# A change to a kernel

A Trainium2 kernel in raw Bass. Each change is traced through the code before it is run; then its result is given, and at the end why.

## The inputs

From the reference program:

~~~python
kernel_name = 'mk_gnn_preln_d4_gnn_r32_9aa2c1'
~~~

The reference program's inputs, by name, type and shape:

~~~text
x: float32 [3125, 256]
src: int32 [50000]
dst: int32 [50000]
edge_attr_5: float32 [50000, 5]
edge_weight: float32 [50000]
L0_gnn_edge_rep: float32 [6250, 256]
L0_gnn_W1: float32 [512, 256]
L0_gnn_g1: float32 [256]
L0_gnn_b1: float32 [256]
L0_gnn_W2a: float32 [256, 512]
L0_gnn_g2a: float32 [512]
L0_gnn_b2a: float32 [512]
L0_gnn_W2b: float32 [512, 256]
L0_gnn_g2b: float32 [256]
L0_gnn_b2b: float32 [256]
L0_gnn_epsilon: float32 []
L1_gnn_lin0_w: float32 [256, 256]
L1_gnn_lin0_b: float32 [256]
L1_gnn_conv_w: float32 [3, 256, 256]
L2_gnn_weight: float32 [256, 256]
L2_gnn_attn_l: float32 [4, 64]
L2_gnn_attn_r: float32 [4, 64]
L3_gnn_W1: float32 [256, 256]
L3_gnn_b1: float32 [256]
L3_gnn_W2: float32 [256, 256]
L3_gnn_b2: float32 [256]
L3_gnn_wa1: float32 [256]
L3_gnn_ba1: float32 [1]
L3_gnn_wa2: float32 [256]
L3_gnn_ba2: float32 [1]
~~~

## The kernel

This version passes the check below. Parts that the changes do not touch are left out, as marked.

~~~python
from contextlib import ExitStack
import concourse.bass as bass
from concourse import mybir
ALU = mybir.AluOpType
ACT = mybir.ActivationFunctionType
F32 = mybir.dt.float32
F32R = mybir.dt.float32r
BF16 = mybir.dt.bfloat16
F16 = mybir.dt.float16
U8 = mybir.dt.uint8
I32 = mybir.dt.int32
AX_X = mybir.AxisListType.X
P = 128
N = 3125
E = 50000
H = 256
NT = -(-N // P)
NP = NT * P
LAST = N - (NT - 1) * P
BLK = 448
NB = -(-N // BLK)
LD = NB * BLK
JH = H // P
NG = 7
NCH = 392
GRP = NCH // NG
NE = -(-E // P)
ROWS_E = E // P
LAST_E = E - ROWS_E * P
NBAT = NCH // 8
KS = 416
NPASS = KS // 8
KQ = KS // 2
PAT = 17152
assert GRP * NG == NCH and NBAT * 8 == NCH and NPASS * 8 == KS and (NCH * P + NT * (P - 1)) // P <= KS
BN_EPS = 1e-5
SPARE = NP * LD
TINY = 1e-20
HEADS = 4
OC = H // HEADS
# ... lines 41 to 44 left out
RING = 6
# ... lines 46 to 53 left out
LG = 5
# ... lines 55 to 59 left out
FRONT_BANKS = (0, 4, 5, 6, 7)
SORT_G = EARLY + -(-NBAT // 3)
LEFT = (GRP - SORT_G) * NG
# ... lines 63 to 74 stand in the diff
assert MID_W == PAIR_0 * 2 * NG and GRP % 2 == 0
class Signal:
    def __init__(self, sem):
        self.sem, self.n, self.extra = sem, 0, 0
    def on(self, ins, by=1):
        ins.then_inc(self.sem, by)
        self.n += by
        return self.n + self.extra
def wait(eng, sem, value):
    if isinstance(value, int) and value <= 0:
        return
    eng.wait_ge(sem, value)
# ... lines 87 to 130 left out
def gnn_kernel(nc, x, src, dst, edge_weight, edge_rep, W1, g1, b1, W2a, g2a, b2a, W2b, g2b, b2b,
# ... lines 132 to 145 left out
    with ExitStack() as ctx:
        def sb(name, shape, dt=F32):
            return ctx.enter_context(nc.sbuf_tensor(name, shape, dt))
        def sem(name):
            return ctx.enter_context(nc.semaphore(name))
# ... lines 151 to 157 stand in the diff
        tab_x = nc.dram_tensor("tab_x", (NP, XE), F32).ap()
        tab_l = nc.dram_tensor("tab_l", (NP, HEADS), F32).ap()
        counts_rows = counts[0:SPARE].rearrange("(r c) o -> r (c o)", c=LD)
        weights_rows = weights[0:SPARE].rearrange("(r c) o -> r (c o)", c=LD)
        W_ = NT * H
        reg_at = -(-nc.sbuf_base // 32) * 32
        reg = sb("reg", [P, 6 * W_])
        def rounded(name, at, n):
            return nc.alloc_sbuf_tensor_at(name, [P, n], F32R, offset=reg_at + 4 * at)
        def typed(name, at, n, dt):
            return nc.alloc_sbuf_tensor_at(name, [P, n], dt, offset=at)
        def view(at, *dims):
            n = 1
            for d in dims:
                n *= d
            v = reg[:, at:at + n]
            if len(dims) == 1:
                return v
            if len(dims) == 2:
                return v.rearrange("p (a b) -> p a b", a=dims[0])
            return v.rearrange("p (a b c) -> p a b c", a=dims[0], b=dims[1])
        RA, RB, RC, RD, RE, RF = (k * W_ for k in range(6))
        x_nat = view(RA, NT, H)
        g_nat = view(RB, NT, H)
# ... lines 182 to 186 left out
        zeros = ring_t[:, 0:BLK]
# ... lines 188 to 209 left out
        en, en_odd = view(RD, NT, H), view(RB, NT, H)
        F0 = RE
        unit_at = F0
        unit_hot = [typed(f"unit_hot{k}", reg_at + 4 * unit_at + 2 * k * 8 * P, 8 * P, BF16) for k in range(2)]
        at = F0 + 8 * P
        hot_s = [typed(f"hot_s{k}", reg_at + 4 * at + 2 * k * BLK, KS, BF16) for k in range(8)]; at += 4 * BLK
        hot_l = [typed(f"hot_l{k}", reg_at + 4 * at + 4 * k * P, 2 * P, BF16) for k in range(8)]; at += 8 * P
        lane, slot = view(at, NCH), view(at + NCH, NCH); at += 2 * NCH
        int_a, int_b = view(at, NCH).bitcast(I32), view(at + NCH, NCH).bitcast(I32); at += 2 * NCH
        mean_row = view(at, H); at += H
# ... lines 220 to 243 stand in the diff
        rows_at = (tuple(RF + DR + k * UW for k in range(ROWS)),) * 4 + (
            (RF + LD, RF + LD + UW, RD + ROWS * UW, RD + (ROWS + 1) * UW),)
        assert DR + ROWS * UW <= W_ and LD + 2 * UW <= W_ and (ROWS + 2) * UW <= W_
        supT, x0T, dinv_row = view(RD, JH, NP), view(RE, JH, NP), view(RF, DR)
        gT2 = view(RF, JH, NP)
        xt_nat, xt_edge = view(RD, NT, XW), view(RD + NT * XW, NT, XE)
# ... lines 250 to 275 left out
        t_hi, t_nlo, t_w, t_cell, t_c, t_wc, vals_c, pay1 = [table(k) for k in range(8)]
        dist = [dist0, pay1[:, 0:P]]
        cw4 = typed("cw4", wts_at + 4 * 8 * NCH, 4 * NCH, BF16)[:, :].rearrange("p (c f) -> p c f", f=4)
        assert 10 * NCH <= CONV
        ix_w = wts[:, CONV:CONV + NCH].bitcast(I32)
        vals_w = wts[:, CONV + NCH:CONV + 2 * NCH]
        ix_c = wts[:, CONV + 2 * NCH:CONV + 3 * NCH].bitcast(I32)
# ... lines 283 to 288 stand in the diff
        after_p = sb("after_p", [P, P])
        steps = sb("steps", [P, KS], F16)
        absg, nb_row = sb("absg", [P, H]), sb("nb_row", [P, H])
        tile_ix = sb("tile_ix", [P, KS], I32)
        consts = sb("consts", [P, 16])
        my_row, spare, k_col, t_col, neg_a = (
            consts[:, 0:1], consts[:, 1:1 + NG], consts[:, 8:12], consts[:, 12:16], sb("neg_a", [P, JH]))
# ... lines 296 to 304 left out
        sc = sb("sc", [P, 4, NT])
        dinv = sb("dinv", [P, NT])
        a2 = sb("a2", [P, NT])
        epsc = sb("epsc", [P, 4])
        i_src, i_dst = base_i, tot[:, :].bitcast(I32)
        el = sb("el", [P, NT, HEADS])
        al = sb("al", [P, NT, HEADS])
        am = sb("am", [P, 2, NT])
        cnt = am[:, 1, :]
# ... lines 314 to 322 stand in the diff
        memset_done, consts_ready, raw_ready, x_loaded, er_loaded, w_loaded, w1_loaded = names(
            "memset_done", "consts_ready", "raw_ready", "x_loaded", "er_loaded", "w_loaded", "w1_loaded")
        g_loaded, w1_signed, zeroed_c, zeroed_w, conv_loaded = names(
            "g_loaded", "w1_signed", "zeroed_c", "zeroed_w", "conv_loaded")
# ... lines 327 to 329 left out
        centred, tables_stored, cells_ready_cp, cells_stored, raw_cvt = names(
            "centred", "tables_stored", "cells_ready_cp", "cells_stored", "raw_cvt")
        totals_ready, scanned, tables_ready = names("totals_ready", "scanned", "tables_ready")
        hot_ready, sorted_n, low_ready, dist_ready, hw_ready, deg_done = names(
# ... lines 334 to 336 left out
        pair_loaded = [sem(f"pair_loaded{k}") for k in range(2)]
        pair_tested, pair_tot, pair_ready = names("pair_tested", "pair_tot", "pair_ready")
        r_loaded = [sem(f"r_loaded{k}") for k in range(2)]
        count_added, weight_added, pool_go = names("count_added", "weight_added", "pool_go")
        tile_col, tile_row, tile_ready = names("tile_col", "tile_row", "tile_ready")
        s_low_ready, s_ix_ready, low_T, low_copied, low_stored = names(
# ... lines 343 to 352 stand in the diff
        ring_used, att_sig, att_mul = sem("ring_used"), sem("att_sig"), sem("att_mul")
        rows_high, rows_low = sem("rows_high"), sem("rows_low")
        lhs_in, lhs_high, lhs_low = sem("lhs_in"), sem("lhs_high"), sem("lhs_low")
        bnn_var, bnn_std, bnn_scale, bnn_relu = sem("bnn_var"), sem("bnn_std"), sem("bnn_scale"), sem("bnn_relu")
        sup_tail = sem("sup_tail")
        gat_w_ready, xt_stored, gi_ready, gat_loaded, l_stored, x_plus = names(
            "gat_w_ready", "xt_stored", "gi_ready", "gat_loaded", "l_stored", "x_plus")
        edge_l = [sem(f"edge_l{s}") for s in range(NSPLIT)]
        edge_x = [sem(f"edge_x{s}") for s in range(NSPLIT)]
        gi_cleared = sem("gi_cleared")
        exp_in, exp_out = sem("exp_in"), sem("exp_out")
        late_rows, xi_ready, xj_ready, out_t, stored = names("late_rows", "xi_ready", "xj_ready", "out_t", "stored")
        tail0, x_added = sem("tail0"), sem("x_added")
        def nat(d, rows=NP):
            return d[0:(NT - 1) * P].rearrange("(t p) c -> p t c", p=P)
# ... lines 368 to 373 left out
        def bcast(v, n):
            return v.unsqueeze(2).to_broadcast([v.shape[0], v.shape[1], n])
        def empty_bank(eng, g, also=()):
            eng.wait_ge(filled, g + 1)
# ... lines 378 to 383 stand in the diff
        def unit(q):
            return q // PU, q % PU // GU, q % GU // 2, q % 2
# ... lines 386 to 395 left out
        def lhs_split(pi, part):
            return lhs_r[lhs_at[pi][part]][:, :].rearrange("p (t c) -> p t c", c=H)
# ... lines 398 to 403 left out
        def high_rows(q):
# ... lines 405 to 415 left out
            else:
                nc.scalar.activation(high, ring[q % RING][:, 0:w], ACT.Identity,
                                     scale=dinv[:, t:t + 1]).then_inc(rows_high, 1)
        def low_rows(q):
            pi, _, t, _ = unit(q)
            w = unit_width(q)
            rows, high, low = ring[q % RING][:, 0:w], rows_split(pi, q)[:, 0:w].bitcast(F32), low_part(q)[:, 0:w]
# ... lines 423 to 426 left out
            else:
                nc.vector.scalar_tensor_tensor(low, rows, dinv[:, t:t + 1], high, ALU.mult,
                                               ALU.subtract).then_inc(rows_low, 1)
# ... lines 430 to 438 left out
        def _(sp):
            sp.wait_ge(memset_done, 1)
            full = 3 * P * P
            for raw, dram in ((raw_dst, dst), (raw_src, src), (raw_w, edge_weight)):
                sp.dma_start(raw[:, 0:3, :], dram[0:full].rearrange("(b p e) -> p b e", p=P, e=P)).then_inc(raw_ready, 16)
                sp.dma_start(raw[0:ROWS_E - 3 * P, 3, :], dram[full:ROWS_E * P].rearrange("(p e) -> p e", e=P)).then_inc(raw_ready, 16)
# ... lines 445 to 455 stand in the diff
                    sp.dma_start(rows[t * P:(t + 1) * P].rearrange("r (a b) -> r a b", a=NB), wide).then_inc(zeroed, 16)
                sp.dma_start(flat[SPARE:SPARE + n * P].rearrange("(a p) o -> p (a o)", p=P), zeros[:, 0:n]).then_inc(zeroed, 16)
            sp.wait_ge(low_copied, 1)
            sp.dma_start(low_rows_d[0:3 * P].rearrange("(b p) e -> p b e", p=P),
                         low_sb[:, 0:3 * P].rearrange("p (b e) -> p b e", e=P)).then_inc(low_stored, 16)
            sp.dma_start(low_rows_d[3 * P:KS], low_sb[4 * P - KS:P, 3 * P:4 * P]).then_inc(low_stored, 16)
            sp.wait_ge(low_stored, 32)
            def load_cells(g):
                sp.wait_ge(same_ready, cells_free(g))
                k, _ = cells_slot(g)
                sp.dma_start(cells_b[k], cells[g * NG:(g + 1) * NG].rearrange("a e -> (a e)").unsqueeze(0).to_broadcast([P, NG * P])).then_inc(r_loaded[k], 16)
            def load_low(i):
                if i >= 2:
                    sp.wait_ge(oT_ready, i - 1)
                sp.dma_start(dr[i % 2][:, :], low_rows_d[8 * i:8 * i + 8].rearrange("a e -> (a e)").unsqueeze(0).to_broadcast([P, 8 * P])).then_inc(dr_loaded[i % 2], 16)
            def store_z(s):
# ... lines 472 to 478 stand in the diff
                if i + 2 < NPASS:
                    load_low(i + 2)
                store_z(2 * i)
                store_z(2 * i + 1)
                for q in range(4 * i, 4 * i + 4):
                    if TESTED.get(q, GRP) + 2 < GRP:
# ... lines 485 to 491 stand in the diff
                sp.dma_start(cells_b[i % 2], cells[g * NG:(g + 1) * NG].rearrange("a e -> (a e)").unsqueeze(0).to_broadcast([P, NG * P])).then_inc(pair_loaded[i % 2], 16)
            sp.wait_ge(same_ready, NG * GRP)
# ... lines 494 to 501 stand in the diff
            def load_unit(q):
                pi, gi, t, h = unit(q)
# ... lines 504 to 509 left out
            def stream(pi):
                if pi == 1:
                    sp.wait_ge(weight_added, 16 * NE)
# ... lines 513 to 560 left out
        def _(pool):
# ... lines 562 to 575 left out
            def add_count(k):
                if k % NG == 0:
                    pool.wait_ge(cells_ready, k // NG + 1)
                    wait(pool, count_added, 16 * k)
# ... lines 580 to 582 left out
            def add_weight(k):
                if k < MID_W and k % NG == 0:
                    pool.wait_ge(cells_ready, k // NG + 1)
                    wait(pool, weight_added, 16 * k)
# ... lines 587 to 590 left out
                    pool.sem_inc(pool_go, 1)
                pool.indirect_dma_start(weights, bass.IndirectOffsetOnAxis(ap=ix_w[:, k:k + 1], axis=0),
# ... lines 593 to 599 stand in the diff
            done_c = done_w = 0
            def add_counts(n):
                nonlocal done_c
                for k in range(done_c, min(NE, done_c + n)):
                    add_count(k)
                done_c = min(NE, done_c + n)
# ... lines 606 to 611 left out
            add_counts(W_FROM)
            pool.wait_ge(zeroed_w, 16 * (NT + 1))
            while done_c < C_FIRST:
                add_counts(NG)
# ... lines 616 to 626 stand in the diff
                add_counts(NG)
                add_weights(W_MID[k % len(W_MID)])
            assert done_w == MID_W
            add_weights(NE)
            pool.memset(i_src[:, :], N).then_inc(gi_cleared, 1)
            pool.memset(i_dst[:, :], N).then_inc(gi_cleared, 1)
            pool.wait_ge(gi_cleared, 2)
            full = (NT - 1) * P
            for ix, dram in ((i_src, src), (i_dst, dst)):
                pool.dma_start(ix[:, 0:NT - 1], dram[0:full].rearrange("(t p) -> p t", p=P)).then_inc(gi_ready, 16)
                pool.dma_start(ix[0:LAST, NT - 1:NT], dram[full:N].unsqueeze(1)).then_inc(gi_ready, 16)
            pool.wait_ge(gi_ready, 64)
            pool.wait_ge(l_stored, 16)
            for s in range(NSPLIT):
                for t in range(s * LG, (s + 1) * LG):
                    pool.indirect_dma_start(el[:, t, :], None, tab_l,
                                            bass.IndirectOffsetOnAxis(ap=i_src[:, t:t + 1], axis=0)).then_inc(edge_l[s], 16)
# ... lines 644 to 651 left out
        def _(act):
# ... lines 653 to 655 left out
            def layernorm(k, before=lambda q: None, stage=None, dest=None):
                def apply(q):
                    act.wait_ge(ln_scale, k * (NT // LG) + q + 1)
                    for t in range(q * LG, (q + 1) * LG):
                        act.activation(g_nat[:, t, :], x_nat[:, t, :], ACT.Relu, bias=sc[:, 3, t:t + 1],
                                       scale=sc[:, 2, t:t + 1]).then_inc(ln_out, 1)
# ... lines 662 to 707 left out
            def load_cells(g):
                wait(act, same_ready, cells_free(g))
                k, _ = cells_slot(g)
                act.dma_start(cells_b[k], cells[g * NG:(g + 1) * NG].rearrange("a e -> (a e)").unsqueeze(0).to_broadcast([P, NG * P])).then_inc(r_loaded[k], 16)
# ... lines 712 to 722 left out
            load_cells(2)
            copy_pairs("P", g_nat)
# ... lines 725 to 733 stand in the diff
                for c in range(8 * i, 8 * i + 8):
                    wait(act, sorted_n, c - 7)
                    h, u = hot_l[c % 8], unit_hot[i % 2][:, c % 8 * P:(c % 8 + 1) * P]
                    act.activation(h[:, 0:P], u, ACT.Copy, scale=pay1[:, c:c + 1])
                    act.activation(h[:, P:2 * P], u, ACT.Copy, scale=pay2[:, c:c + 1]).then_inc(lanes_ready, 1)
                if i % 3 == 0:
                    load_cells(EARLY + i // 3 + 2)
                if i == 30:
                    act.wait_ge(centred, 2)
                    act.wait_ge(tables_stored, 16 * 4)
# ... lines 744 to 759 stand in the diff
            def high_lhs(pi, s, dest, got):
                act.wait_ge(lhs_in, lhs_step(pi, s))
                act.activation(dest, got, ACT.Copy).then_inc(lhs_high, 1)
            def high_step(pi, s):
                ts = slice(s * LG, (s + 1) * LG)
                got = en if pi == 0 else view(lhs_at[pi][1], NT, H)
# ... lines 766 to 773 left out
            for stage, dest, nj in (("h2", h2T, 2 * JH), ("h3", h3T, JH)):
                if stage == "h3":
                    act.wait_ge(filled, number["h2", (2 * JH - 1, NB - 1)] + 1)
                for j in range(nj):
# ... lines 778 to 784 left out
                    for b in range(NB):
                        act.activation(dest[:, j, b * BLK:(b + 1) * BLK], dest[:, j, b * BLK:(b + 1) * BLK], ACT.Relu,
                                       bias=sc[:, 3, j:j + 1], scale=sc[:, 2, j:j + 1]).then_inc(bnn_relu, 1)
# ... lines 788 to 791 left out
            for j in range(JH):
                for b in range(NB):
                    bank = empty_bank(act, number["x0", (j, b)])
                    emptied(act.activation(x0T[:, j, b * BLK:(b + 1) * BLK], bank[:, 0:BLK], ACT.Relu,
                                           bias=vec[:, V0["lin0_b"] + j:V0["lin0_b"] + j + 1]))
# ... lines 797 to 815 left out
            for j in range(JH):
                for b in range(NB):
                    bank = empty_bank(act, number["xi", (j, b)])
                    emptied(act.activation(xiT[:, j, b * BLK:(b + 1) * BLK], bank[:, 0:BLK], ACT.Identity,
                                           bias=vec[:, V0["ab1"] + j:V0["ab1"] + j + 1]))
            for b in range(NB):
                bank = empty_bank(act, number["a1", (b,)])
                emptied(act.activation(a1row[:, b * BLK:(b + 1) * BLK], bank[:, 0:BLK], ACT.Identity,
                                       bias=epsc[:, 1:2]))
# ... lines 825 to 841 left out
        def _(pe):
# ... lines 843 to 987 left out
            for b, o in enumerate((0, P, 2 * P, KS - P)):
                m = pe.transpose(ps[6][:, b * P:(b + 1) * P], s_low[:, o:o + P], ident[:, :])
            m.then_inc(low_T, 1)
            pe.wait_ge(tile_ready, 1)
            pe.wait_ge(low_copied, 1)
# ... lines 993 to 998 stand in the diff
                    pe.wait_ge(z_ready, q - 1)
                if q % 4 == 0:
# ... lines 1001 to 1010 stand in the diff
                pe.wait_ge(low_ready, c + 1)
                pe.matmul(deg_bank[:, 0:2 * NT], low[c % 4], hw[c // 8 % 2][:, c % 8, :], start=(c == 0), stop=(c == NCH - 1),
                          skip_group_check=True).then_inc(deg_done, 1)
# ... lines 1014 to 1037 stand in the diff
                for q in range(4 * i, 4 * i + 4):
                    wait(pe, en_added, 2 * (q - 3))
                    for k in (2 * q, 2 * q + 1):
# ... lines 1041 to 1046 stand in the diff
                for y in range(NG):
                    for k in range(NG):
                        o = (k * NG + y) * P
                        m = pe.matmul(pair_bank_w[i % 2][:, 4 * y:4 * y + 4], cross[i % 2][:, o:o + P],
                                      cw4[:, (2 * (PAIR_0 + i) + 1) * NG + k, :], start=(k == 0), stop=(k == NG - 1),
                                      skip_group_check=True)
# ... lines 1053 to 1102 left out
        def _(v):
            step = Signal(ctx.enter_context(nc.semaphore("dve_step")))
            loop_signals = [step]
            def do(ins):
                v.wait_ge(step.sem, step.on(ins))
# ... lines 1108 to 1141 left out
            def max_zero(t):
                return v.tensor_scalar(t, t, 0.0, None, ALU.max)
# ... lines 1144 to 1193 left out
            def group_cells(g):
                v.wait_ge(same_tot, g + 1)
                gs = slice(g * NG, (g + 1) * NG)
                got = tot_bank[:, 0:4 * NG].rearrange("p (k f) -> p k f", f=4)
# ... lines 1198 to 1208 left out
            for t in range(NT):
                wait(v, totals_ready, t - 1)
                v.tensor_scalar(masks[:, t % 2 * NCH:(t % 2 + 1) * NCH], t_hi, float(t), None, ALU.is_equal, ALU.add,
                                accum_out=tot[:, t:t + 1]).then_inc(totals_ready, 1)
            do(v.tensor_copy(cols_ps, cols[:, :]))
# ... lines 1214 to 1220 stand in the diff
            do(v.tensor_scalar(sign, sign, 2.0, -1.0, ALU.mult, ALU.add))
            do(v.tensor_tensor(absg[:, :], absg[:, :], sign, ALU.mult))
            v.wait_ge(w1_loaded, 16)
            v.tensor_tensor(w1[:, :, :], w1[:, :, :], sign.unsqueeze(1).to_broadcast([P, 2 * JH, H]), ALU.mult).then_inc(w1_signed, 1)
# ... lines 1225 to 1245 left out
            for t in range(NT):
# ... lines 1247 to 1251 left out
                last = v.copy_predicated(pos, mask_t, scan[t % 2])
# ... lines 1253 to 1261 left out
            def centre(k, nat_t):
                bank = empty_bank(v, number["mean", (k,)])
                v.tensor_scalar(mean_row, bank[:, 0:H], 1.0 / N, None, ALU.mult).then_inc(drained_v, 1)
                after(number["mean", (k,)])
                v.tensor_tensor(nat_t, nat_t, mean_row.unsqueeze(1).to_broadcast([P, NT, H]), ALU.subtract).then_inc(centred, 1)
                v.wait_ge(centred, k + 1)
            def one_hots(i):
                wait(v, lanes_ready, 8 * (i - 1))
                v.tensor_tensor(unit_hot[i % 2][:, :].rearrange("p (k e) -> p k e", k=8), cols_ps.unsqueeze(1).to_broadcast([P, 8, P]),
                                bcast(lane[:, 8 * i:8 * i + 8], P), ALU.is_equal).then_inc(unit_ready, 1)
                for c in range(8 * i, 8 * i + 8):
                    wait(v, sorted_n, c - 7)
# ... lines 1274 to 1279 stand in the diff
                wait(v, deg_done, 8 * (i - 1))
                cs, h = slice(8 * i, 8 * i + 8), hw[i % 2]
                do(v.tensor_tensor(h[:, :, NT:2 * NT], cols_ps[:, 0:NT].unsqueeze(1).to_broadcast([P, 8, NT]), bcast(t_hi[:, cs], NT),
                                   ALU.is_equal))
                v.tensor_tensor(h[:, :, 0:NT], h[:, :, NT:2 * NT], bcast(t_w[:, cs], NT), ALU.mult).then_inc(hw_ready, 1)
            for i in range(NBAT):
# ... lines 1286 to 1288 left out
                if i == 33:
                    v.wait_ge(q_high_ready, 1)
                    v.tensor_tensor(q_low[:, :], q_nat.rearrange("p t c -> p (t c)"), lhs_r[RB][:, :].bitcast(F32), ALU.subtract).then_inc(q_ready, 1)
# ... lines 1292 to 1297 left out
            v.wait_ge(sorted_n, NCH)
# ... lines 1299 to 1303 left out
            v.tensor_scalar(s_low, sort_bank[1][:, 0:KS], -1.0, None, ALU.add).then_inc(s_low_ready, 1)
            v.wait_ge(tile_row, 1)
            v.tensor_copy(tile_ix[0:1, :], ps[7][0:1, 0:KS]).then_inc(tile_ready, 1)
            v.wait_ge(low_T, 1)
            v.tensor_copy(low_sb[:, :], ps[6][:, :]).then_inc(low_copied, 1)
            v.wait_ge(zeroed_c, 16 * (NT + 1))
            v.wait_ge(zeroed_w, 16 * (NT + 1))
            def destination_T(i):
# ... lines 1312 to 1382 stand in the diff
                                ALU.is_equal).then_inc(hotd_ready, 1)
            def messages(i):
                v.wait_ge(z_loaded[i % 3], 16 * (i // 3 + 1))
# ... lines 1386 to 1396 stand in the diff
                    v.wait_ge(m_sum, q + 1)
                    wait(v, en_added, k - 1)
                    at_t = (en, en_odd)[k % 2][:, bass.ds(tiles[k % 8], 1), :]
# ... lines 1400 to 1405 stand in the diff
                for k in range(NG):
                    c = (2 * (PAIR_0 + i) + 1) * NG + k
# ... lines 1408 to 1410 left out
            def pair_cells(i):
# ... lines 1412 to 1414 left out
                got = pair_bank_w[i % 2][:, 0:4 * NG].rearrange("p (k f) -> p k f", f=4)
# ... lines 1416 to 1439 left out
            def edge_new(s):
                for t in range(s * LG, (s + 1) * LG):
                    last = v.scalar_tensor_tensor(en[:, t, :], nb_row[:, :], cnt[:, t:t + 1], en[:, t, :], ALU.mult, ALU.subtract)
# ... lines 1443 to 1464 left out
            for r, (stage, src_T, nj, gam, bet) in enumerate((("h2", h2T, 2 * JH, "g2a", "b2a"), ("h3", h3T, JH, "g2b", "b2b"))):
                for j in range(nj):
                    for b in range(NB):
                        v.wait_ge(drained_a, nth[number[stage, (j, b)]])
                        last = v.bn_stats(stats[:, j * NB + b, :], src_T[:, j, b * BLK:min(N, (b + 1) * BLK)])
# ... lines 1470 to 1637 left out
~~~

## The check

Each version is built for the chip and then run in the instruction-level simulator with its race detector on. The run must end, and the outputs must be finite and agree with the reference within bounds. A version can fail by a data race, a semaphore race, a deadlock, NaN or inf, wrong values, a read of memory that it has not written, or a refusal by the build. The simulator fills memory that was never written with NaN and refuses most reads of bytes that still belong to an earlier tile.

## Change 1, to the kernel above

~~~diff
--- before.py
+++ after.py
@@ -63,12 +63,14 @@
 TESTS = [range(q * LEFT // KQ, (q + 1) * LEFT // KQ) for q in range(KQ)]
 TESTED = {q: SORT_G + n // NG for q in range(KQ) for n in TESTS[q] if n % NG == NG - 1}
 assert len(TESTED) == GRP - SORT_G
-ZS, SQ = 8, 4
+ZS = 8
+ZW = 2 * H + 8
+P_PART = 7
 C_FIRST = 112
-C_PER = 1
-W_FROM, W_PER, W_MID = 42, 7, (7, 7, 4, 3, 7)
+C_EVERY = 8
+W_FROM, W_PER, W_MID = 42, 7, (4,) * 15 + (3,)
 FIRST_W = -(-max(0, C_FIRST - W_FROM) // NG) * W_PER
-LEFT_C = -(-(NE - -(-(C_FIRST + KS // 4 * C_PER) // NG) * NG) // NG)
+LEFT_C = -(-(NE - -(-(C_FIRST + KS // C_EVERY) // NG) * NG) // NG)
 MID_W = -(-FIRST_W // NG) * NG + sum(W_MID[k % len(W_MID)] for k in range(LEFT_C))
 PAIR_0 = -(-MID_W // (2 * NG))
 PAIRS = GRP // 2 - PAIR_0
@@ -151,7 +153,7 @@
         ctx.enter_context(nc.allow_non_contiguous_dma(reason="channel vectors onto partitions"))
         counts = nc.dram_tensor("counts", (SPARE + NG * P, 1), F32).ap()
         weights = nc.dram_tensor("weights", (SPARE + 2 * NG * P, 1), F32).ap()
-        tab_p = nc.dram_tensor("tab_p", (NP, H), F32).ap()
+        tab_p = nc.dram_tensor("tab_p", (NP, 2 * H), F32).ap()
         zbuf = nc.dram_tensor("zbuf", (P, KS, H), F32).ap()
         cells = nc.dram_tensor("cells", (NCH, P), F32).ap()
         low_rows_d = nc.dram_tensor("low_rows_d", (KS, P), BF16).ap()
@@ -220,24 +222,31 @@
         assert at <= F0 + W_
         tmp_s = [view(at + k * KS, KS) for k in range(2)]; at += 2 * KS
         low_sb = typed("low_sb", reg_at + 4 * at, 4 * P, BF16); at += 2 * P
-        assert at <= F0 + 11264
-        gp = view(F0, 8, H)
-        Z_AT = F0 + 8 * H
-        zz = [view(Z_AT + k * 2 * H, 2 * H) for k in range(ZS)]
-        zsq = [view(Z_AT + (ZS + k) * 2 * H, 2 * H) for k in range(SQ)]
-        assert (ZS + SQ) * 2 * H <= 24 * H
-        def z_both(q):
-            return view(Z_AT + q % ZS * 2 * H, 2, (ZS + q % SQ - q % ZS) * 2 * H)[:, :, 0:2 * H]
-        zsum = view(F0, 4 * H)
-        dr = [typed(f"dr{k}", reg_at + 4 * (F0 + 32 * H) + 2 * k * 8 * P, 8 * P, BF16) for k in range(2)]
-        oT = [rounded(f"oT{k}", F0 + 36 * H + k * 8 * P, 8 * P) for k in range(2)]
+        low_sb_end = at
+        at = F0 + 28 * H
+        p_high_r = [rounded(f"p_high_r{k}", at + k * P_PART * H, P_PART * H) for k in range(2)]
+        p_high = [t[:, :].bitcast(F32).rearrange("p (t c) -> p t c", c=H) for t in p_high_r]
+        assert low_sb_end <= at and at + 2 * P_PART * H <= 6 * W_ - NG * P
+        gp_r = rounded("gp_r", F0, 8 * 2 * H)
+        gp = gp_r[:, :].bitcast(F32).rearrange("p (k c) -> p k c", c=2 * H)
+        Z_AT = F0 + 16 * H
+        zz = [view(Z_AT + k * ZW, ZW) for k in range(ZS)]
+        def z_rows(q):
+            return view(Z_AT + q % ZS * ZW + 2, 2, H + 2)[:, :, 0:H]
+        at = Z_AT + ZS * ZW
+        dr = [typed(f"dr{k}", reg_at + 4 * at + 2 * k * 8 * P, 8 * P, BF16) for k in range(2)]
+        at += 8 * P
+        oT = [rounded(f"oT{k}", at + k * 8 * P, 8 * P) for k in range(2)]
+        at += 2 * 8 * P
+        ident_r = rounded("ident_r", at, P)
+        assert at + P <= 6 * W_ - NG * P and at >= F0 + 28 * H + 2 * P_PART * H
         at = F0 + 44 * H
         low = [view(at + k * P, P) for k in range(4)]
         dist0 = view(at + 4 * P, P)
         assert at + 5 * P <= 6 * W_ - NG * P
         zin = [view(F0 + 8 * H + k * 8 * H, 8, H) for k in range(3)]
         hot_d = [view(F0 + k * 8 * P, 8, P) for k in range(2)]
-        var_t, mean_t = view(F0, H), view(F0 + H, H)
+        diag_t = view(F0, JH, P)
         uT, h2T, h3T = view(RD, JH, NP), view(RE, 2 * JH, NP), view(RD, JH, NP)
         lhs_at = ((RB, RE), (RB, RC), (RB, RC), (RB, RC), (RB, RE))
         DR = (NB - 1) * BLK
@@ -283,6 +292,8 @@
         s_ix = w1_flat[:, 0:KS].bitcast(I32)
         s_low = w1_flat[:, KS:2 * KS]
         ident = sb("ident", [P, P])
+        bn_c = sb("bn_c", [P, 8, JH])
+        g_col, b_col = sb("g_col", [P, JH]), sb("b_col", [P, JH])
         ones = sb("ones", [P, P])
         cols = sb("cols", [P, P])
         prior = sb("prior", [P, P])
@@ -314,9 +325,9 @@
         banks = ctx.enter_context(nc.psum_tensor("banks", [P, 8 * 512], F32))
         ps = [banks[:, k * 512:(k + 1) * 512] for k in range(8)]
         pair_bank_w = (ps[1], ps[6])
-        deg_bank, tot_bank, stat_bank, sort_bank = ps[0], ps[1], ps[4], (ps[4], ps[5])
+        deg_bank, tot_bank, stat_bank, sort_bank = ps[0], ps[1], (ps[6], ps[7]), (ps[4], ps[5])
         mask, cols_ps = banks[:, 2 * 512:2 * 512 + NG * P], banks[:, 2 * 512 + NG * P:4 * 512]
-        nb_ps, zacc = ps[2][:, 0:H], banks[:, 6 * 512:8 * 512]
+        nb_ps = ps[2][:, 0:H]
         assert NG * P + P == 2 * 512
         def names(*given):
             return [sem(n) for n in given]
@@ -343,10 +354,12 @@
             "s_low_ready", "s_ix_ready", "low_T", "low_copied", "low_stored")
         gathered = [sem(f"gathered{k}") for k in range(8)]
         dr_loaded = [sem(f"dr_loaded{k}") for k in range(2)]
-        oT_ready, zq_done, z_ready, sq_ready, z_acc = names("oT_ready", "zq_done", "z_ready", "sq_ready", "z_acc")
+        oT_ready, zq_done, z_ready, z_acc, pads_ready = names("oT_ready", "zq_done", "z_ready", "z_acc", "pads_ready")
+        p_high_ready, p_low_ready = names("p_high_ready", "p_low_ready")
+        p_stored = [sem(f"p_stored{k}") for k in range(2)]
         z_stored = [sem(f"z_stored{k}") for k in range(ZS // 2)]
-        stat_done, bn_var, bn_std, edge_bn, deg_var, deg_std, abs_a, a_cols, gT_scaled = names(
-            "stat_done", "bn_var", "bn_std", "edge_bn", "deg_var", "deg_std", "abs_a", "a_cols", "gT_scaled")
+        bn_var, bn_std, deg_var, deg_std, nb_ready, nb_rows, gT_scaled = names(
+            "bn_var", "bn_std", "deg_var", "deg_std", "nb_ready", "nb_rows", "gT_scaled")
         z_loaded = [sem(f"z_loaded{k}") for k in range(3)]
         hotd_ready, msg_ready, m_sum, en_added = names("hotd_ready", "msg_ready", "m_sum", "en_added")
         ring_full = [sem(f"ring_full{k}") for k in range(RING)]
@@ -378,6 +391,7 @@
             return ps[bank_of[g]]
         def tiles_of(key, per):
             return range(key[-1] * per, min(NT, key[-1] * per + per))
+        p_parts = [range(a, min(NT, a + P_PART)) for a in range(0, NT, P_PART)]
         passes = ["agg0", "agg10", "agg11", "agg12", "agg3"]
         GU = 2 * NT
         PU = len(GROUPS) * GU
@@ -445,11 +459,13 @@
                 sp.dma_start(raw[ROWS_E - 3 * P:ROWS_E - 3 * P + 1, 3, 0:LAST_E],
                              dram[ROWS_E * P:E].unsqueeze(0)).then_inc(raw_ready, 16)
             sp.dma_start(absg[:, :], g1.unsqueeze(0).to_broadcast([P, H])).then_inc(g_loaded, 16)
-            sp.dma_start(nb_row[:, :], b1.unsqueeze(0).to_broadcast([P, H])).then_inc(g_loaded, 16)
+            sp.dma_start(g_col[:, :], g1.rearrange("(j p) -> p j", p=P)).then_inc(g_loaded, 16)
+            sp.dma_start(b_col[:, :], b1.rearrange("(j p) -> p j", p=P)).then_inc(g_loaded, 16)
             sp.dma_start(epsc[:, 0:1], epsilon.unsqueeze(0).to_broadcast([P, 1])).then_inc(g_loaded, 16)
             sp.dma_start(w1[:, :, :], W1.rearrange("(j p) n -> p j n", p=P)).then_inc(w1_loaded, 16)
             sp.wait_ge(memset_done, 2)
-            sp.dma_start(tab_p[N:NP], zeros[0:NP - N, 0:H]).then_inc(tables_stored, 16)
+            sp.dma_start(tab_p[N:NP].rearrange("r (a b) -> r a b", a=2),
+                         zeros[0:NP - N, 0:H].unsqueeze(1).to_broadcast([NP - N, 2, H])).then_inc(tables_stored, 16)
             wide = zeros.unsqueeze(1).to_broadcast([P, NB, BLK])
             for rows, flat, zeroed, n in ((counts_rows, counts, zeroed_c, NG), (weights_rows, weights, zeroed_w, 2 * NG)):
                 for t in range(NT):
@@ -472,7 +488,7 @@
                 sp.wait_ge(z_ready, 2 * s + 2)
                 for q in (2 * s, 2 * s + 1):
                     sp.dma_start(zbuf[:, 2 * q:2 * q + 2, :],
-                                 zz[q % ZS].rearrange("p (a c) -> p a c", c=H)).then_inc(z_stored[s % (ZS // 2)], 16)
+                                 z_rows(q)).then_inc(z_stored[s % (ZS // 2)], 16)
             load_low(0)
             load_low(1)
             for i in range(NPASS):
@@ -485,7 +501,6 @@
                         load_cells(TESTED[q] + 2)
             for s in range(ZS // 2):
                 sp.wait_ge(z_stored[s], 32 * len(range(s, KQ // 2, ZS // 2)))
-            sp.wait_ge(z_acc, KQ)
             def load_pair(i):
                 wait(sp, pair_tested, NG * (i - 1))
                 g = 2 * (PAIR_0 + i)
@@ -494,8 +509,8 @@
             load_pair(0)
             load_pair(1)
             for i in range(NPASS):
-                if i == 2:
-                    sp.wait_ge(stat_done, 1)
+                if i == 0:
+                    sp.wait_ge(z_acc, KQ)
                 if i >= 3:
                     sp.wait_ge(m_sum, 4 * (i - 2))
                 sp.dma_start(zin[i % 3], zbuf[:, 8 * i:8 * i + 8, :]).then_inc(z_loaded[i % 3], 16)
@@ -593,7 +608,7 @@
                                         vals_w[:, k:k + 1], None, compute_op=ALU.add).then_inc(weight_added, 16)
             def gather(k):
                 if k >= 8 and k % 2 == 0:
-                    pool.wait_ge(z_ready, (k - 8) // 2 + 1)
+                    pool.wait_ge(zq_done, (k - 8) // 2 + 1)
                     pool.sem_inc(pool_go, 1)
                 pool.indirect_dma_start(gp[:, k % 8, :], None, tab_p,
                                         bass.IndirectOffsetOnAxis(ap=s_ix[:, k:k + 1], axis=0)).then_inc(gathered[k % 8], 16)
@@ -616,11 +631,13 @@
                 add_weights(W_PER)
             pool.wait_ge(s_ix_ready, 1)
             pool.wait_ge(tables_stored, 16 * 4)
+            for k in range(2):
+                pool.wait_ge(p_stored[k], 16 * (len(p_parts[k::2]) + 2 * ((len(p_parts) - 1) % 2 == k)))
             pool.sem_inc(pool_go, 1)
             for k in range(KS):
                 gather(k)
-                if k % 4 == 3:
-                    add_counts(C_PER)
+                if k % C_EVERY == C_EVERY - 1:
+                    add_counts(1)
             add_counts(-done_c % NG)
             add_weights(-done_w % NG)
             for k in range(-(-(NE - done_c) // NG)):
@@ -725,9 +742,27 @@
             load_cells(3)
             load_cells(5)
             act.wait_ge(centred, 1)
-            act.dma_start(nat(tab_p), g_nat[:, 0:NT - 1, :]).then_inc(tables_stored, 16)
-            act.dma_start(tab_p[(NT - 1) * P:(NT - 1) * P + 48], g_nat[0:48, NT - 1, :]).then_inc(tables_stored, 16)
-            act.dma_start(tab_p[(NT - 1) * P + 48:N], g_nat[48:LAST, NT - 1, :]).then_inc(tables_stored, 16)
+            def store_rows(got, t0, part, s):
+                cs = slice(part * H, (part + 1) * H)
+                end = t0 + got.shape[1]
+                full = min(end, NT - 1)
+                act.dma_start(tab_p[t0 * P:full * P, cs].rearrange("(t p) c -> p t c", p=P),
+                              got[:, 0:full - t0, :]).then_inc(s, 16)
+                if end == NT:
+                    o, k = full * P, full - t0
+                    act.dma_start(tab_p[o:o + 48, cs], got[0:48, k, :]).then_inc(s, 16)
+                    act.dma_start(tab_p[o + 48:N, cs], got[48:LAST, k, :]).then_inc(s, 16)
+            for k, ts in enumerate(p_parts):
+                n = len(ts)
+                if k >= 2:
+                    act.wait_ge(p_stored[k % 2], 16 * (k // 2))
+                    act.wait_ge(p_low_ready, k - 1)
+                act.activation(p_high_r[k % 2][:, 0:n * H].rearrange("p (t c) -> p t c", c=H),
+                               g_nat[:, ts[0]:ts[-1] + 1, :], ACT.Copy).then_inc(p_high_ready, 1)
+                act.wait_ge(p_high_ready, k + 1)
+                store_rows(p_high[k % 2][:, 0:n, :], ts[0], 0, p_stored[k % 2])
+            act.wait_ge(p_low_ready, len(p_parts))
+            store_rows(lhs_split(0, 0).bitcast(F32), 0, 1, tables_stored)
             load_cells(4)
             for i in range(NBAT):
                 act.wait_ge(unit_ready, i + 1)
@@ -744,16 +779,23 @@
                     act.activation(lhs_r[RB][:, :], q_nat, ACT.Copy).then_inc(q_high_ready, 1)
             for i in range(NPASS):
                 for q in range(4 * i, 4 * i + 4):
-                    act.wait_ge(z_ready, q + 1)
-                    act.activation(zsq[q % SQ], zz[q % ZS], ACT.Square).then_inc(sq_ready, 1)
-                    for c in (2 * q, 2 * q + 1) if i < NBAT else ():
-                        act.activation(dist[c % 2], cols[:, :], ACT.Abs, bias=t_nlo[:, c:c + 1]).then_inc(dist_ready, 1)
-                        act.wait_ge(dist_ready, c + 1)
-                        wait(act, deg_done, c - 3)
-                        act.activation(low[c % 4], dist[c % 2], ACT.Relu, bias=1.0, scale=-1.0).then_inc(low_ready, 1)
-            act.wait_ge(g_loaded, 48)
+                    act.wait_ge(zq_done, q + 1)
+                    if q == 0:
+                        act.wait_ge(pads_ready, 1)
+                    if q >= ZS:
+                        act.wait_ge(z_stored[q // 2 % (ZS // 2)], 32 * (q // ZS))
+                        act.wait_ge(z_acc, q - ZS + 1)
+                    act.activation(z_rows(q), ps[4 + q % 2].rearrange("p (a c) -> p a c", c=H), ACT.Copy).then_inc(z_ready, 1)
+            act.wait_ge(g_loaded, 64)
             act.wait_ge(bn_var, 1)
-            act.activation(var_t, var_t, ACT.Sqrt).then_inc(bn_std, 1)
+            act.activation(bn_c[:, 3, :], bn_c[:, 2, :], ACT.Sqrt).then_inc(bn_std, 1)
+            for c in range(NCH):
+                if c % 8 == 0:
+                    wait(act, m_sum, 4 * (c // 8 - 1))
+                act.activation(dist[c % 2], cols[:, :], ACT.Abs, bias=t_nlo[:, c:c + 1]).then_inc(dist_ready, 1)
+                act.wait_ge(dist_ready, c + 1)
+                wait(act, deg_done, c - 3)
+                act.activation(low[c % 4], dist[c % 2], ACT.Relu, bias=1.0, scale=-1.0).then_inc(low_ready, 1)
             act.wait_ge(deg_var, 1)
             act.activation(sc[:, 1, :], sc[:, 0, :], ACT.Sqrt).then_inc(deg_std, 1)
             act.activation(gT[:, :, :], gT[:, :, :], ACT.Identity, scale=epsc[:, 3:4]).then_inc(gT_scaled, 1)
@@ -993,6 +1035,7 @@
             pe.wait_ge(q_ready, 1)
             q_high = lhs_r[RB][:, :].rearrange("p (t c) -> p t c", c=H)
             q_lo = q_low[:, :].rearrange("p (t c) -> p t c", c=H)
+            gp_rows = gp_r[:, :].rearrange("p (k c) -> p k c", c=2 * H)
             tiles = [None] * KS
             def add_q(q):
                 if q >= 2:
@@ -1001,10 +1044,25 @@
                     pe.wait_ge(oT_ready, q // 4 + 1)
                     tiles[2 * q:2 * q + 8] = [pe.value_load(tile_ix[0:1, k:k + 1], min_val=0, max_val=NT - 1) for k in range(2 * q, 2 * q + 8)]
                 for k in (2 * q, 2 * q + 1):
+                    pe.wait_ge(gathered[k % 8], 16 * (k // 8 + 1))
+                bank, s = ps[4 + q % 2], 2 * q % 8
+                for part in range(2):
+                    pe.matmul(bank[:, 0:2 * H], ident_r[:, :], gp_rows[:, s:s + 2, part * H:(part + 1) * H],
+                              start=part == 0, stop=False, skip_group_check=True)
+                for k in (2 * q, 2 * q + 1):
                     for part in (q_high, q_lo):
-                        m = pe.matmul(ps[4 + q % 2][:, k % 2 * H:(k % 2 + 1) * H], oT[q // 4 % 2][:, k % 8 * P:(k % 8 + 1) * P],
-                                      part[:, bass.ds(tiles[k], 1), :], start=part is q_high, stop=part is q_lo)
+                        m = pe.matmul(bank[:, k % 2 * H:(k % 2 + 1) * H], oT[q // 4 % 2][:, k % 8 * P:(k % 8 + 1) * P],
+                                      part[:, bass.ds(tiles[k], 1), :], start=False, stop=part is q_lo, skip_group_check=True)
                 m.then_inc(zq_done, 1)
+            def square_sums(q):
+                pe.wait_ge(z_ready, q + 1)
+                for k in range(2):
+                    for j in range(JH):
+                        o = 2 + k * (H + 2) + j * P
+                        a = o - 2 if j == 0 else o
+                        m = pe.matmul(stat_bank[j][:, 0:P + 2], zz[q % ZS][:, o:o + P], zz[q % ZS][:, a:a + P + 2],
+                                      start=(q == 0 and k == 0), stop=(q == KQ - 1 and k == 1))
+                m.then_inc(z_acc, 1)
             def degrees(c):
                 if c % 8 == 0:
                     pe.wait_ge(hw_ready, c // 8 + 1)
@@ -1014,24 +1072,19 @@
             for i in range(NPASS):
                 for q in range(4 * i, 4 * i + 4):
                     add_q(q)
-                    if i and i <= NBAT:
-                        degrees(2 * q - 8)
-                        degrees(2 * q - 7)
+                    if q >= 2:
+                        square_sums(q - 2)
                     if q - 2 in TESTED:
                         group_totals(TESTED[q - 2])
+            square_sums(KQ - 2)
+            square_sums(KQ - 1)
             for q in (KQ - 2, KQ - 1):
                 if q in TESTED:
                     group_totals(TESTED[q])
-            pe.wait_ge(z_acc, KQ + 1)
-            for part in range(2):
-                for k in range(2):
-                    o = (2 * part + k) * H
-                    m = pe.matmul(stat_bank[:, part * H:(part + 1) * H], ones[:, :], zsum[:, o:o + H], start=(k == 0), stop=(k == 1))
-            m.then_inc(stat_done, 1)
-            pe.wait_ge(abs_a, 1)
+            pe.wait_ge(nb_ready, 1)
             for j in range(JH):
-                m = pe.transpose(ps[5][:, j * P:(j + 1) * P], absg[:, j * P:(j + 1) * P], ident[:, :])
-            m.then_inc(a_cols, 1)
+                m = pe.matmul(nb_ps[:, j * P:(j + 1) * P], bn_c[:, 7, j:j + 1].to_broadcast([P, P]), ident[:, :], start=True, stop=True)
+            m.then_inc(nb_rows, 1)
             for i in range(NPASS):
                 pe.wait_ge(hotd_ready, i + 1)
                 pe.wait_ge(msg_ready, i + 1)
@@ -1041,6 +1094,9 @@
                         m = pe.matmul(ps[4 + q % 4][:, k % 2 * H:(k % 2 + 1) * H], hot_d[i % 2][:, k % 8, :], zin[i % 3][:, k % 8, :],
                                       start=True, stop=True)
                     m.then_inc(m_sum, 1)
+                    if i < NBAT:
+                        degrees(2 * q)
+                        degrees(2 * q + 1)
             def pair_totals(i):
                 pe.wait_ge(pair_tested, NG * (i + 1))
                 wait(pe, pair_ready, i - 1)
@@ -1214,7 +1270,7 @@
             do(v.memset(mask[:, 0:(NG - 1) * P], 1.0))
             do(v.tensor_copy(mask[:, (NG - 1) * P:NG * P], prior[:, :]))
             equal_group(0)
-            v.wait_ge(g_loaded, 48)
+            v.wait_ge(g_loaded, 64)
             sign = scan[0][:, 0:H]
             v.tensor_scalar(epsc[:, 3:4], epsc[:, 0:1], 1.0, None, ALU.add)
             do(v.tensor_scalar(sign, absg[:, :], 0.0, None, ALU.is_ge))
@@ -1274,6 +1330,12 @@
                     v.tensor_scalar(hot_s[c % 8][:, :], steps[:, :], slot[:, c:c + 1], None, ALU.is_equal).then_inc(hot_ready, 1)
             for k, nat_t in enumerate((g_nat, q_nat)):
                 centre(k, nat_t)
+            do(v.tensor_copy(ident_r[:, :], ident[:, :]))
+            for k, ts in enumerate(p_parts):
+                tiles_k = slice(ts[0], ts[-1] + 1)
+                v.wait_ge(p_high_ready, k + 1)
+                v.tensor_tensor(lhs_split(0, 0)[:, tiles_k, :], g_nat[:, tiles_k, :], p_high[k % 2][:, 0:len(ts), :],
+                                ALU.subtract).then_inc(p_low_ready, 1)
             group_cells(2)
             equal_group(3)
             def degree_rows(i):
@@ -1312,71 +1374,48 @@
                 v.wait_ge(dr_loaded[i % 2], 16 * (i // 2 + 1))
                 wait(v, zq_done, 4 * (i - 1))
                 v.tensor_scalar(oT[i % 2][:, :], dr[i % 2][:, :], my_row, None, ALU.is_equal).then_inc(oT_ready, 1)
-            def add_z(q):
-                for k in (2 * q, 2 * q + 1):
-                    v.wait_ge(gathered[k % 8], 16 * (k // 8 + 1))
-                v.wait_ge(zq_done, q + 1)
-                wait(v, z_stored[q // 2 % (ZS // 2)], 32 * (q // ZS))
-                k = 2 * q % 8
-                v.tensor_tensor(zz[q % ZS], ps[4 + q % 2],
-                                gp[:, k:k + 2, :].rearrange("p a c -> p (a c)"), ALU.add).then_inc(z_ready, 1)
-            zacc2 = zacc.rearrange("p (a b) -> p a b", a=2)
-            def sum_z(q):
-                v.wait_ge(sq_ready, q + 1)
-                if q == 0:
-                    v.tensor_copy(zacc2, z_both(0)).then_inc(z_acc, 1)
-                    return
-                v.wait_ge(z_acc, q)
-                v.tensor_tensor(zacc2, zacc2, z_both(q), ALU.add).then_inc(z_acc, 1)
+            z_ring = view(Z_AT, ZS, ZW)
+            v.wait_ge(low_stored, 32)
+            v.memset(z_ring[:, :, 0:2], 1.0)
+            v.memset(z_ring[:, :, H + 2:H + 4], 1.0)
+            v.memset(z_ring[:, :, 2 * H + 4:2 * H + 6], 1.0).then_inc(pads_ready, 1)
             destination_T(0)
             for i in range(NPASS):
                 if i + 1 < NPASS:
                     destination_T(i + 1)
-                if i < NBAT:
-                    degree_rows(i)
                 for q in range(4 * i, 4 * i + 4):
-                    add_z(q)
-                    if q >= 2:
-                        sum_z(q - 2)
                     if q - 4 in TESTED:
                         group_cells(TESTED[q - 4])
                     for n in TESTS[q]:
                         equal_cells(SORT_G + n // NG, n % NG)
-            sum_z(KQ - 2)
-            sum_z(KQ - 1)
-            v.wait_ge(z_acc, KQ)
-            v.tensor_copy(zsum, zacc).then_inc(z_acc, 1)
             v.memset(en, 0.0)
             v.memset(en_odd, 0.0)
             for q in range(KQ - 4, KQ):
                 if q in TESTED:
                     group_cells(TESTED[q])
-            v.wait_ge(stat_done, 1)
-            do(v.tensor_scalar(mean_t, stat_bank[:, 0:H], 1.0 / E, None, ALU.mult))
-            do(v.tensor_tensor(var_t, mean_t, mean_t, ALU.mult))
-            do(v.scalar_tensor_tensor(var_t, stat_bank[:, H:2 * H], 1.0 / E, var_t, ALU.mult, ALU.subtract))
-            do(max_zero(var_t))
-            v.tensor_scalar(var_t, var_t, BN_EPS, None, ALU.add).then_inc(bn_var, 1)
-            v.wait_ge(deg_done, NCH)
-            do(v.tensor_copy(cnt, deg_bank[:, NT:2 * NT]))
-            do(v.tensor_scalar(dinv[:, :], deg_bank[:, 0:NT], 0.0, None, ALU.is_gt))
-            do(v.tensor_tensor(sc[:, 2, :], deg_bank[:, 0:NT], dinv[:, :], ALU.mult))
-            do(v.tensor_tensor(sc[:, 2, :], sc[:, 2, :], dinv[:, :], ALU.subtract))
-            v.tensor_scalar(sc[:, 0, :], sc[:, 2, :], 1.0, None, ALU.add).then_inc(deg_var, 1)
+            v.wait_ge(z_acc, KQ)
+            mean_c, sq_c, var_c, std_c, a_c, ra_c, bt_c, nb_c = (bn_c[:, k, :] for k in range(8))
+            for j in range(JH):
+                o = 2 if j == 0 else 0
+                v.tensor_tensor(diag_t[:, j, :], stat_bank[j][:, o:o + P], ident[:, :], ALU.mult)
+                last = v.tensor_scalar(mean_c[:, j:j + 1], stat_bank[j][:, 0:1] if j == 0 else stat_bank[j][:, P:P + 1], 1.0 / E, None, ALU.mult)
+            do(last)
+            do(v.tensor_reduce(sq_c, diag_t, AX_X, ALU.add))
+            do(v.tensor_tensor(var_c, mean_c, mean_c, ALU.mult))
+            do(v.scalar_tensor_tensor(var_c, sq_c, 1.0 / E, var_c, ALU.mult, ALU.subtract))
+            do(max_zero(var_c))
+            v.tensor_scalar(var_c, var_c, BN_EPS, None, ALU.add).then_inc(bn_var, 1)
+            do(v.tensor_scalar(bt_c, g_col[:, :], 0.0, None, ALU.is_ge))
+            do(v.tensor_scalar(bt_c, bt_c, 2.0, -1.0, ALU.mult, ALU.add))
+            do(v.tensor_tensor(bt_c, g_col[:, :], bt_c, ALU.mult))
             v.wait_ge(bn_std, 1)
-            do(v.reciprocal(var_t, var_t))
-            do(v.tensor_tensor(absg[:, :], absg[:, :], var_t, ALU.mult))
-            v.tensor_scalar(absg[:, :], absg[:, :], TINY, None, ALU.max).then_inc(abs_a, 1)
-            v.wait_ge(abs_a, 1)
-            do(v.reciprocal(var_t, absg[:, :]))
-            do(v.tensor_tensor(nb_row[:, :], nb_row[:, :], var_t, ALU.mult))
-            do(v.tensor_tensor(nb_row[:, :], mean_t, nb_row[:, :], ALU.subtract))
-            do(v.tensor_copy(nb_ps, nb_row[:, :]))
-            v.wait_ge(deg_std, 1)
-            do(v.reciprocal(sc[:, 2, :], sc[:, 1, :]))
-            do(v.tensor_tensor(dinv[:, :], dinv[:, :], sc[:, 2, :], ALU.mult))
-            v.wait_ge(a_cols, 1)
-            do(v.tensor_scalar(neg_a[:, :], ps[5][:, 0:H].rearrange("p (j c) -> p j c", j=JH)[:, :, 0], -1.0, None, ALU.mult))
+            do(v.reciprocal(a_c, std_c))
+            do(v.tensor_tensor(a_c, bt_c, a_c, ALU.mult))
+            do(v.tensor_scalar(a_c, a_c, TINY, None, ALU.max))
+            do(v.reciprocal(ra_c, a_c))
+            do(v.tensor_tensor(nb_c, b_col[:, :], ra_c, ALU.mult))
+            v.tensor_tensor(nb_c, mean_c, nb_c, ALU.subtract).then_inc(nb_ready, 1)
+            do(v.tensor_scalar(neg_a[:, :], a_c, -1.0, None, ALU.mult))
             def destinations(i):
                 wait(v, m_sum, 4 * (i - 1))
                 v.tensor_tensor(hot_d[i % 2], cols_ps.unsqueeze(1).to_broadcast([P, 8, P]), bcast(s_low[:, 8 * i:8 * i + 8], P),
@@ -1386,11 +1425,16 @@
                 v.tensor_tensor(zin[i % 3], zin[i % 3], nb_ps.unsqueeze(1).to_broadcast([P, 8, H]),
                                 ALU.max).then_inc(msg_ready, 1)
             destinations(0)
+            degree_rows(0)
+            v.wait_ge(nb_rows, 1)
+            do(v.tensor_copy(nb_row[:, :], nb_ps))
             messages(0)
             for i in range(NPASS):
                 if i + 1 < NPASS:
                     destinations(i + 1)
                     messages(i + 1)
+                if i + 1 < NBAT:
+                    degree_rows(i + 1)
                 tiles = [v.value_load(tile_ix[0:1, k:k + 1], min_val=0, max_val=NT - 1) for k in range(8 * i, 8 * i + 8)]
                 for k in range(8 * i, 8 * i + 8):
                     q = k // 2
@@ -1400,6 +1444,15 @@
                     v.tensor_tensor(at_t, at_t, ps[4 + q % 4][:, k % 2 * H:(k % 2 + 1) * H].unsqueeze(1), ALU.add).then_inc(en_added, 1)
             v.wait_ge(en_added, KS)
             do(v.tensor_tensor(en, en, en_odd, ALU.add))
+            v.wait_ge(deg_done, NCH)
+            do(v.tensor_copy(cnt, deg_bank[:, NT:2 * NT]))
+            do(v.tensor_scalar(dinv[:, :], deg_bank[:, 0:NT], 0.0, None, ALU.is_gt))
+            do(v.tensor_tensor(sc[:, 2, :], deg_bank[:, 0:NT], dinv[:, :], ALU.mult))
+            do(v.tensor_tensor(sc[:, 2, :], sc[:, 2, :], dinv[:, :], ALU.subtract))
+            v.tensor_scalar(sc[:, 0, :], sc[:, 2, :], 1.0, None, ALU.add).then_inc(deg_var, 1)
+            v.wait_ge(deg_std, 1)
+            do(v.reciprocal(sc[:, 2, :], sc[:, 1, :]))
+            do(v.tensor_tensor(dinv[:, :], dinv[:, :], sc[:, 2, :], ALU.mult))
             def pair_tests(i):
                 v.wait_ge(pair_loaded[i % 2], 16 * (i // 2 + 1))
                 wait(v, pair_tot, i - 1)
~~~

### Trace

1. The diff, in order.
- Constants: `ZW = 520`, `P_PART = 7`, `C_EVERY = 8`, new `W_MID`. `SQ` goes.
- `tab_p` becomes 512 columns wide (high and low halves).
- Register map from `F0`: `p_high_r`, `gp_r`, `zz`, `dr`, `oT`, `ident_r`, `diag_t`.
- New tensors `bn_c`, `g_col`, `b_col`. `stat_bank` becomes `(ps[6], ps[7])`, and `zacc` goes.
- Semaphores: `p_high_ready`, `p_low_ready`, `p_stored`, `pads_ready`, `nb_ready`, `nb_rows` in; `sq_ready`, `stat_done`, `edge_bn`, `abs_a`, `a_cols` out.
- SP: column loads, the pad store, `z_rows` stores, and `z_acc` awaited before the `zin` loads.
- Pool: `gather` waits on `zq_done`; `p_stored` waits; counts every 8 gathers.
- ACT: splits and stores P, copies z from PSUM, and runs the degree distances later.
- PE: identity matmuls add P, `square_sums`, and degrees in the message loop.
- DVE: low half of P, pads, no `add_z` or `sum_z`, column statistics, and degrees later.

2. Constants. NE = 391 and KS = 416. 112 + 52 = 164 rounds up to 168, so `LEFT_C` = ceil(223/7) = 32. `W_MID` sums to 63 per 16 entries, so `MID_W` = 70 + 126 = 196 = 14 × 14 and `PAIR_0` = 14. The assertion on `MID_W` holds. Pool's `done_c` reaches 168 after the rounding call, leaving 32 middle rounds, so `done_w == MID_W` holds too.

3. Register map, in words from `F0`. At `assert at <= F0 + W_` the sum is 1024 + 1792 + 1024 + 784 + 784 + 256 = 5664, and `low_sb` ends at 6752, below 28H = 7168. `p_high_r` holds 7168 to 10752. `gp_r` holds 0 to 4096, `zz` 4096 to 8256, `dr` to 9280, `oT` to 11328, `ident_r` to 11456. The limit 12800 − 896 = 11904 is kept. `low` starts at 11264 and overlaps `oT[1]` and `ident_r`, but ACT writes `low` only after `act.wait_ge(bn_var, 1)`, which follows `z_acc` = KQ, and PE reaches that after its last `add_q`.

4. The P split. The parts are 0–6, 7–13, 14–20, 21–24. `p_stored[0]` receives two increments (32) and `p_stored[1]` receives 1 + 3 (64). Pool's formula gives 16 × 2 and 16 × (2 + 2), which agrees. `tables_stored` gets one increment from SP and three from ACT, which is 64. The low half is written in place over `g_nat` after `p_high_ready`, so ACT's read precedes it. The counts close.

5. Does anything reuse `p_high` before its stores end? DVE sets pads of slots 6 and 7 (7216 to 8256), and SP loads `dr` at 8256, both inside `p_high_r`. Their printed waits are on `low_stored`, not on `p_stored`. DVE has waited on `q_high_ready`, which ACT raises after `tables_stored` = 64, from later stores on the same ACT queue. The Trainium skill's DMA page says that on one queue of one engine a later completed descriptor implies that earlier ones have finished reading, so the chip is plausibly safe. How the race detector treats it is not shown. This is a possible fault, not a decided one.

6. `add_q` and the gather. For k = 8 Pool waits `zq_done` ≥ 1, so slots 0 and 1 have been read. The identity matmuls have N = 512, one bank, and only part 0 starts the group; the later four accumulate. For q = 2, `pe.wait_ge(z_ready, q - 1)` needs 1, which means that ACT has emptied bank 4. The slots and banks close.

7. Statistics. A z slot has pads at 0–1, 258–259 and 516–517, and rows at 2 and 260. For k = 0, j = 0, the moving operand is 0 to 130: ones first, then channels, so the sum is column 0 and the diagonal starts at 2. For j = 1 it is 130 to 260, with the sum at column 128. For k = 1 the starts are 258 and 388. DVE reads exactly these columns, and ACT waits `pads_ready` before its first write. ACT at q = 8 waits `z_stored[0]` ≥ 32 and `z_acc` ≥ 1, both matching slot 0. `nb_ps` is the product of a broadcast column with the identity, giving the row of nb in bank 2, while DVE reads `cols_ps` in bank 3 until `nb_rows`. That closes.

8. Degrees in the message loop. At DVE trip i, `degree_rows(i + 1)` waits `deg_done` ≥ 8i. PE has those after block i − 1, which needs `en_added` ≤ 8i − 8, already raised. ACT for block b needs `m_sum` 4(b − 1). No cycle appears. Where `hw` lives is left out.

9. The removed block. DVE used to end its z loop with `sum_z(KQ - 1)` and `v.wait_ge(z_acc, KQ)`; each `add_z(q)` waited `zq_done` q + 1. All went. What now stands before
`v.memset(en, 0.0)` and `v.memset(en_odd, 0.0)`?
`en_odd` is `view(RB, NT, H)`. PE's `q_high = lhs_r[RB][:, :]` is the same bytes, and every `add_q(q)` up to q = 207 reads it as a moving operand through `part[:, bass.ds(tiles[k], 1), :]`. So is PE's last `add_q` ordered before the memset?

10. DVE's waits in the final trips. `destination_T(51)`, at i = 50, waits `zq_done` ≥ 4 × 50 = 200, covering q ≤ 199. At i = 51 no further `destination_T` runs. `group_cells(TESTED[q - 4])` waits `same_tot` for entries with q − 4 ≤ 203. PE issues that total when `q' - 2` is the entry, so after `add_q(205)` at the latest. Cell loads used by `equal_cells` come from SP after earlier tested groups, and SP's `z_ready` wait for block 50 covers at most q = 203; a load in block 51 would need a tested entry of at least 204 that frees a group two ahead, while the last such group, 53, ends well before that. Nothing covers `add_q(206)` and `add_q(207)`.

11. Does the later `v.wait_ge(z_acc, KQ)` help? It stands after both memsets and after the final `group_cells` loop, so it orders only what follows it, from the statistics on. PE gets its last `oT_ready` (52) from `destination_T(51)`, before the final 4 test trips on DVE, and PE is paced by gathers and by ACT. Thus DVE may write RB while PE reads q rows there. Across engines only semaphores order accesses, by the Trainium skill's architecture page, so this is an unordered write and read. Zeroed q rows could also spoil the last messages, but the race comes first.

12. Remaining places. `diag_t` at `F0` and the `zin` loads both follow `z_acc` = KQ, so `gp` and `zz` are drained. The message matmuls on `ps[6]`, `ps[7]` follow `hotd_ready`, after DVE's reads of the statistics.

13. Weighing. The memset of `en_odd` against PE's final reads of `lhs_r[RB]` is unordered on every schedule by the printed waits, because the wait was moved below it. The `p_high` reuse of step 5 is a weaker second item of the same kind. The forecast is a data race.

Verdict before the run: it fails with a data race (chance of passing: 8 in 100).

### Result

The version failed with a data race.

~~~text
RaceCondition: Single-core race (core 0)
WRITE(reg) without proper synchronization with prior op READ(q_low_55) which is PE instruction #4654, but this WRITE is only synchronized with PE instructions through #4638.
Prior Instruction I-26042 :  PE Matmult out=[dt.float32@banks_set+2304:[[4096, 128], [1, 256]]] in=[dt.float32r@q_low_55_set:R[PE_tmp_26040][[6400, 128], [1, 256]], dt.float32r@oT1_81_set+640:[[1024, 128], [1, 128]]] start_tensor_calc=False stop_tensor_calc=True tile_size=(128, 128) tile_position=(0, 0)  update:S[zq_done]++1
Current Instruction I-38129 : DVE Memset out=[dt.float32@reg_set+19200:[[38400, 128], [1, 6400]]] mode=Const constant=0 
~~~

## Trying a fix

Steps 9 to 11 found this fault. The write is `v.memset(en, 0.0)`, since 19200 is `RD`; step 9 named its neighbour on `RB`. Prior #4654 reads `q_low_55` with `oT1` at +640 into bank 4 at +256, so it ends `add_q(206)`; DVE's order reaches only #4638.

~~~diff
--- before.py
+++ after.py
@@ -1389,4 +1389,5 @@
                     for n in TESTS[q]:
                         equal_cells(SORT_G + n // NG, n % NG)
+            v.wait_ge(zq_done, KQ)
             v.memset(en, 0.0)
             v.memset(en_odd, 0.0)
~~~

`zq_done` reaches `KQ` only with the last matmul of `add_q(207)`, which follows every read of `q_low` and `q_high`, so one wait covers both memsets. No new cycle appears: DVE has given the last `oT_ready` and every test by then, and ACT drains banks without the final group cells. The remaining risk is a second fault in the moved degree work or in left-out reuse of `hw` and the tables. Chance of passing: 77 in 100.

The patched version passed the check.

The run confirms that one `zq_done` wait on DVE above the two memsets closes the reported race and brings no deadlock; the patched version was not run on a chip. The patch cures the fault. It gives up only the overlap of the two memsets with PE's last q products. Moving `v.wait_ge(z_acc, KQ)` above them is another place, though it would also hold them for `square_sums`.

## Why change 1 failed

The rule is in the Trainium skill's architecture overview: engines synchronise only through semaphores. Before the change, each `add_z(q)` waited for `zq_done` q + 1 on DVE, so the last `add_z` put every q product ahead of both memsets. A chip could zero q rows still to be read, so the harm is real though timing-dependent (not run).

The trace in hindsight. The forecast was right. Steps 9 to 11 decided it: no wait covers `add_q(206)`, the very product named.

Step 13 ranks "The memset of `en_odd` against PE's final reads of `lhs_r[RB]`" first; the reported pair is the earlier sibling, `en` against `q_low`. Step 9 quoted both memsets but pursued only `en_odd`. Step 13's "because the wait was moved below it" is loose: the old `z_acc` counted DVE's own sums, and the cover that was lost is the `zq_done` wait in `add_z`.

Step 11's "final 4 test trips" is short: `destination_T(51)` precedes trips 200 to 207, eight.

Step 5 omits slot 5's last pad at word 7212 and DVE's `oT` writes from word 9280, also inside `p_high_r`. The patched version keeps those lines, so its doubt drew no objection from the simulator. On a chip a later packet's write follows an earlier packet's read within one ring, so the reuse is safe if the later stores that `tables_stored` counts use every ring that the last `p_high` stores used. Step 10's remark on group 53 holds although the value of `EARLY` is left out: for any non-negative `EARLY` at most 39 groups remain, so group 53 ends by q = 197.

To carry over. When a block is deleted from one engine, list the semaphore waits that went with it, and check that every later overwrite of aliased memory still follows a wait covering the other engine's last reads, for each buffer cleared.
